# A change to a kernel

A Trainium2 kernel in raw Bass. Each change is traced through the code before it is run; then its result is given, and at the end why.

## The inputs

From the reference program:

~~~python
kernel_name = 'mk_flamingo_gated_d1_seqx_r8_158b79'
~~~

The reference program's inputs, by name, type and shape:

~~~text
x: float32 [4, 256, 256]
ctx_512: float32 [4, 256, 64]
g_xattn: float32 [1]
g_ffn: float32 [1]
L0_xattn_W_k: float32 [64, 64]
L0_xattn_b_k: float32 [64]
L0_xattn_ln_gamma: float32 [256]
L0_xattn_ln_beta: float32 [256]
L0_ffn_gate_weight: float32 [16, 256]
L0_ffn_e_score_correction_bias: float32 [16]
L0_ffn_gate_w: float32 [16, 128, 256]
L0_ffn_up_w: float32 [16, 128, 256]
L0_ffn_down_w: float32 [16, 256, 128]
L0_ffn_sh_gate_w: float32 [256, 256]
L0_ffn_sh_up_w: float32 [256, 256]
L0_ffn_sh_down_w: float32 [256, 256]
~~~

## The kernel

This version passes the check below. Parts that the changes do not touch are left out, as marked.

~~~python
from contextlib import ExitStack
import concourse.bass as bass
from concourse import mybir
F32 = mybir.dt.float32
F32R = mybir.dt.float32r
ALU = mybir.AluOpType
ACT = mybir.ActivationFunctionType
AX = mybir.AxisListType
P = 128
B, S, D = 4, 256, 256
CD = 64
E, FE = 16, 128
FS = 256
GROUPS, TOPK_GROUPS, TOPK = 4, 2, 4
ROUTED_SCALE = 2.5
NT = B * S // P
HALF = 4
HTOK = HALF * P
C = D // P
NSH = FS // P
NF = NSH + E
WCOL = 2 * C * P + D
GU = 2 * C * P
SIM_SCALE = float(D) ** -0.5
LN_EPS, SIM_EPS = 1e-5, 1e-6
PEN = float(2.0 ** 127)
OUT_OF_GROUP = -PEN / 2
WEIGHTED_LAST = (NSH, NSH + 1)
V_GAMMA, V_BETA, V_BIAS, V_GATES = 0, S, 2 * S, 2 * S + E
VROW = 2 * S + E + 2
def build(nc, x, ctxw, vecs, route_w, w_packed, out):
    x_v = x.rearrange("(t p) d -> p t d", p=P)
    out_v = out.rearrange("(t p) d -> p t d", p=P)
    w_v = w_packed.rearrange("n p c -> p n c")
    weight_rows = nc.dram_tensor("weight_rows", (2 * E, HTOK), F32, kind="Internal").ap()
    with ExitStack() as ctx:
        def sb(name, shape, dt=F32):
            return ctx.enter_context(nc.sbuf_tensor(name, shape, dt))
        def sem(name):
            return ctx.enter_context(nc.semaphore(name))
        bank = [ctx.enter_context(nc.psum_tensor(f"bank{i}", [P, 512], F32)) for i in range(8)]
        gate_ps, up_ps = bank[0:2], bank[2:4]
        acc_ps = [bank[4:6], bank[6:8]]
        kv_ps, kvT_ps = bank[4], [bank[5], bank[6], bank[5], bank[5]]
        lnT_ps = [bank[0], bank[1], bank[6], bank[7]]
        qT_ps = [bank[2], bank[3], bank[6], bank[7]]
        sim_ps = [bank[0], bank[1], bank[6], bank[7]]
        hT_ps = [bank[2], bank[3], bank[6], bank[7]]
        logitT_ps, logit_ps = [bank[4], bank[6]], [bank[5], bank[7]]
        first_row_ps = bank[6]
        fin_ps = [bank[4], bank[5], bank[0], bank[1]]
        ident = sb("ident", [P, P])
        before = sb("before", [P, GROUPS, GROUPS])
        zeros = sb("zeros", [P, HTOK], F32R)
        half_neg = sb("half_neg", [P, 2])
        vec = sb("vec", [P, VROW])
        gamma, beta = vec[:, V_GAMMA:V_GAMMA + S], vec[:, V_BETA:V_BETA + S]
        gamma_scaled = sb("gamma_scaled", [P, S])
        gates = sb("gates", [P, 2])
        cw = sb("cw", [CD + 1, B * S + CD])
        gw = sb("gw", [P, C, E])
        gw_parts = sb("gw_parts", [P, C, 2 * E], F32R)
        kv = sb("kv", [P, NT, CD])
        kvT = sb("kvT", [CD, B * S])
        xs = sb("xs", [P, NT, D])
        ln = sb("ln", [P, NT, D])
        lnT = sb("lnT", [P, B, C, S])
        qT = sb("qT", [CD, B, S])
        centred = sb("centred", [P, NT, S])
        logit = sb("logit", [P, NT, S])
        prob = sb("prob", [P, NT, S])
        x1 = sb("x1", [P, NT, D])
        hid = ln
        hT_hi = sb("hT_hi", [P, 2, C, HTOK], F32R)
        hT_lo = sb("hT_lo", [P, 2, C, HTOK], F32R)
        stats = sb("stats", [P, 3, NT, 6])
        meanvar = sb("meanvar", [P, 3, NT, 2])
        var_eps = sb("var_eps", [P, 3, NT])
        rstd = sb("rstd", [P, 3, NT])
        shift = sb("shift", [P, HALF])
        neg_max = sb("neg_max", [P, NT])
        exp_sum = sb("exp_sum", [P, NT])
        exp_rec = sb("exp_rec", [P, NT])
        attn_scale = sb("attn_scale", [P, NT])
# ... lines 85 to 109 left out
        act_hi, act_lo = sb("act_hi", [P, 2, HTOK], F32R), sb("act_lo", [P, 2, HTOK], F32R)
        ffnT = sb("ffnT", [P, 2, C, HTOK])
        x_in = [sem(f"x_in{b}") for b in range(B)]
        ctxw_in, vec_in, gw_in = sem("ctxw_in"), sem("vec_in"), sem("gw_in")
        w_in = [sem(f"w_in{i}") for i in range(2)]
        row_in = [sem(f"row_in{i}") for i in range(2)]
        rows_out = [sem(f"rows_out{c}") for c in range(2)]
        out_done = sem("out_done")
        ident_ready, consts_ready = sem("ident_ready"), sem("consts_ready")
        gates_ready, zeros_ready, warm_done = sem("gates_ready"), sem("zeros_ready"), sem("warm_done")
        kv_done, kvT_done = sem("kv_done"), sem("kvT_done")
        kv_ready, kvT_ready = sem("kv_ready"), sem("kvT_ready")
        dve_order = sem("dve_order")
        var_ready, rstd_ready = sem("var_ready"), sem("rstd_ready")
        def per_batch(name):
            return [sem(f"{name}{b}") for b in range(B)]
        ln_ready, lnT_done, lnT_ready = per_batch("ln_ready"), per_batch("lnT_done"), per_batch("lnT_ready")
        qT_done, qT_ready = per_batch("qT_done"), per_batch("qT_ready")
        sim_done, sim_read = per_batch("sim_done"), per_batch("sim_read")
        logits_ready, scale_ready, x1_ready = per_batch("logits_ready"), per_batch("scale_ready"), per_batch("x1_ready")
        max_ready, exp_ready = per_batch("max_ready"), per_batch("exp_ready")
        hid_ready, hT_done = per_batch("hid_ready"), per_batch("hT_done")
        hThi_ready, hTlo_ready = per_batch("hThi_ready"), per_batch("hTlo_ready")
        scaled_ready, gamma_ready, shift_ready = sem("scaled_ready"), sem("gamma_ready"), sem("shift_ready")
        gwhi_ready, gwlo_ready = sem("gwhi_ready"), sem("gwlo_ready")
        logitT_done, logitT_ready = sem("logitT_done"), sem("logitT_ready")
        logit_done, route_logit_ready, score_ready = sem("logit_done"), sem("route_logit_ready"), sem("score_ready")
# ... lines 137 to 145 left out
        def tiles(b):
            return (2 * b, 2 * b + 1)
        def batch_cols(b):
            return slice(b % 2 * S, (b % 2 + 1) * S)
# ... lines 150 to 153 left out
        def each_step(eng, step, between):
            def straight(first, last):
                for k in range(first, last):
                    step(k, k % 2, k)
                    for piece in between.get(k, ()):
                        piece()
            def loop(first, last):
                with eng.Fori(first // 2, last // 2) as j:
                    for s in range(2):
                        step(2 * j + s, s, first)
            straight(0, NF + 2)
            loop(NF + 2, 2 * NF - 2)
            straight(2 * NF - 2, 2 * NF)
        @block.sync
        def _(sp):
            def load_slice(n, par):
                sp.dma_start(w_raw[:, bass.ds(n, 1), :], w_v[:, bass.ds(n, 1), :]).then_inc(w_in[par], 16)
# ... lines 171 to 173 left out
            def write_rows(h):
                sp.wait_ge(blk_ready, h + 1)
                rows = weight_rows[h * E:(h + 1) * E, :].rearrange("(c n) (t q k) -> c q (n t) k", c=2, q=4, k=32)
                for c in range(2):
                    sp.dma_start(rows[c], w_blk[:, h, 32 * c:32 * c + 32]).then_inc(rows_out[c], 16)
            for b in range(B):
                sp.dma_start(xs[:, 2 * b:2 * b + 2, :], x_v[:, 2 * b:2 * b + 2, :]).then_inc(x_in[b], 16)
            ahead = 8
            for n in range(ahead):
                if n >= 2:
                    sp.wait_ge(w_in[n % 2], 16 * (n // 2))
                load_slice(n, n % 2)
            write_rows(0)
            sp.wait_ge(rows_out[0], 16)
# ... lines 188 to 211 left out
        def _(pool):
# ... lines 213 to 224 left out
            def root(layer, b):
                roots[0] += 1
                pool.wait_ge(var_ready, roots[0])
                t = slice(2 * b, 2 * b + 2)
                nc.gpsimd.tensor_tensor(rstd[:, layer, t], var_eps[:, layer, t], half_neg[:], ALU.pow)\
                  .then_inc(rstd_ready, 1)
# ... lines 231 to 234 left out
            def low_gu(k, n, par):
                low(k, n, par, slice(0, GU), hi_gu, lo_gu)
            def low_d(k, n, par):
                low(k, n, par, slice(GU, WCOL), hi_d, lo_d)
# ... lines 239 to 242 left out
                base = 0 if first + 1 < NF else NF
                if first + 1 < 2 * NF:
                    low_d(k + 1, k + (1 - base), 1 - par)
            for b in range(B):
                root(0, b)
            pool.wait_ge(gwhi_ready, 1)
            nc.gpsimd.tensor_tensor(gw_parts[:, :, E:2 * E], gw[:], gw_parts[:, :, 0:E].bitcast(F32), ALU.subtract)\
              .then_inc(gwlo_ready, 1)
            low_gu(0, 0, 0)
            root(1, 0)
            root(1, 1)
            pool.wait_ge(scaled_ready, 1)
            nc.gpsimd.tensor_tensor(x1[:, 3, :], prob[:, 3, :], xs[:, 3, :], ALU.add).then_inc(x1_ready[1], 1)
            root(2, 0)
            root(2, 1)
            pool.wait_ge(hid_ready[1], 2)
# ... lines 259 to 261 left out
            each_step(pool, step, {2: [lambda: root(1, 3)], 8: [lambda: root(2, 2)], 10: [lambda: root(2, 3)]})
        @block.scalar
        def _(act):
            act.dma_start(cw[:], ctxw).then_inc(ctxw_in, 16)
            act.dma_start(vec[:], vecs.partition_broadcast(P).rearrange("p o v -> p (o v)")).then_inc(vec_in, 16)
            act.dma_start(gw[:], route_w.rearrange("(c p) e -> p c e", p=P)).then_inc(gw_in, 16)
            def high(n, par, cols, done):
                nc.scalar.copy(w_hi[:, par, cols], w_raw[:, bass.ds(n, 1), cols].rearrange("p o c -> p (o c)"))\
                  .then_inc(done, 1)
            def high_gu(k, n, par, landed, free=True):
                if landed is not None:
                    act.wait_ge(w_in[par], landed)
                if free:
                    act.wait_ge(up_done, k - 1)
                high(n, par, slice(0, GU), hi_gu)
            def high_d(k, n, par, free=True):
                if free:
                    act.wait_ge(down_done, k - 1)
                high(n, par, slice(GU, WCOL), hi_d)
            def kvT_copy(b):
                act.wait_ge(kvT_done, b + 1)
                nc.scalar.copy(kvT[:, b * S:(b + 1) * S], kvT_ps[b][0:CD, batch_cols(b)]).then_inc(kvT_ready, 1)
            def kv_copy(h):
                act.wait_ge(kv_done, h + 1)
                nc.scalar.copy(kv[:, HALF * h:HALF * h + HALF, :].rearrange("p t d -> p (t d)"),
                               kv_ps[:, 0:HALF * CD]).then_inc(kv_ready, 1)
            def ln_copy(b):
                act.wait_ge(lnT_done[b], 1)
                nc.scalar.copy(lnT[:, b, :, :].rearrange("p c t -> p (c t)"), lnT_ps[b][:, :])\
                  .then_inc(lnT_ready[b], 1)
            def q_copy(b):
                act.wait_ge(qT_done[b], 1)
                nc.scalar.copy(qT[:, b, :], qT_ps[b][0:CD, 0:S]).then_inc(qT_ready[b], 1)
            def softmax_exp(b):
                act.wait_ge(max_ready[b], 1)
                for t in tiles(b):
                    nc.scalar.activation(prob[:, t, :], logit[:, t, :], ACT.Exp, bias=neg_max[:, t:t + 1],
                                         accum_out=exp_sum[:, t:t + 1]).then_inc(exp_ready[b], 1)
# ... lines 300 to 327 left out
            table_change = {6: lambda: (softmax_exp(2), softmax_exp(3)), 15: lambda: logit_exp(1)}
            kv_copy(0)
            kvT_copy(0)
            kvT_copy(1)
            act.wait_ge(vec_in, 16)
            nc.scalar.activation(gates[:], vec[:, V_GATES:V_GATES + 2], ACT.Tanh).then_inc(gates_ready, 1)
            nc.scalar.activation(gamma_scaled[:], gamma, ACT.Copy, scale=SIM_SCALE).then_inc(gamma_ready, 1)
            act.wait_ge(gw_in, 16)
            nc.scalar.copy(gw_parts[:, :, 0:E], gw[:]).then_inc(gwhi_ready, 1)
            ln_copy(0)
            ln_copy(1)
            q_copy(0)
            high_gu(0, 0, 0, 16, False)
            kv_copy(1)
            q_copy(1)
            kvT_copy(2)
            act.wait_ge(shift_ready, 1)
            for t in range(HALF, NT):
                nc.scalar.activation(ln[:, t, :], xs[:, t, :], ACT.Identity, scale=rstd[:, 0, t:t + 1],
                                     bias=shift[:, t - HALF:t - HALF + 1]).then_inc(ln_ready[t // 2], 1)
            softmax_exp(0)
            kvT_copy(3)
            ln_copy(2)
            ln_copy(3)
            softmax_exp(1)
            q_copy(2)
            q_copy(3)
            act.wait_ge(scale_ready[1], 1)
            nc.scalar.activation(prob[:, 3, :], prob[:, 3, :], ACT.Copy, scale=attn_scale[:, 3:4])\
              .then_inc(scaled_ready, 1)
            high_d(0, 0, 0, False)
            high_gu(1, 1, 1, 16, False)
            hidden_high(0)
# ... lines 361 to 371 left out
        def _(dve):
            order = [0]
            def mark(ins):
                order[0] += 1
                ins.then_inc(dve_order, 1)
                return order[0]
            def link(ins):
                dve.wait_ge(dve_order, mark(ins))
            def mean_var(layer, b, source, scale2, eps):
                marks = [mark(nc.vector.bn_stats(stats[:, layer, t, :], source(t))) for t in tiles(b)]
                for t, stats_done in zip(tiles(b), marks):
                    dve.wait_ge(dve_order, stats_done)
                    ins = nc.vector.bn_aggr(meanvar[:, layer, t, :], stats[:, layer, t, :])
                link(ins)
                ts = slice(2 * b, 2 * b + 2)
                nc.vector.tensor_scalar(var_eps[:, layer, ts], meanvar[:, layer, ts, 1], scale2, eps,
                                        ALU.mult, ALU.add).then_inc(var_ready, 1)
            def normalise(layer, b, n_root, source, dst, ready):
                dve.wait_ge(rstd_ready, n_root)
                for t in tiles(b):
                    nc.vector.tensor_scalar(dst[:, t, :], source[:, t, :], meanvar[:, layer, t, 0:1],
                                            rstd[:, layer, t:t + 1], ALU.subtract, ALU.mult).then_inc(ready[b], 1)
            def x_stats(b):
                dve.wait_ge(x_in[b], 16)
                mean_var(0, b, lambda t: xs[:, t, :], 1.0, LN_EPS)
            def sim_of(b, t):
                return sim_ps[b][:, (t % 2) * S:(t % 2 + 1) * S]
            def sim_stats(b):
                dve.wait_ge(sim_done[b], 1)
                mean_var(1, b, lambda t: sim_of(b, t), SIM_SCALE ** 2, SIM_EPS)
            def sim_centre(b):
                for t in tiles(b):
                    nc.vector.scalar_tensor_tensor(centred[:, t, :], sim_of(b, t), meanvar[:, 1, t, 0:1], gamma_scaled[:],
                                                   ALU.subtract, ALU.mult).then_inc(sim_read[b], 1)
            def sim_logits(b, n_root):
                dve.wait_ge(rstd_ready, n_root)
                dve.wait_ge(sim_read[b], 2)
                for t in tiles(b):
                    ins = nc.vector.scalar_tensor_tensor(logit[:, t, :], centred[:, t, :], rstd[:, 1, t:t + 1], beta,
                                                         ALU.mult, ALU.add)
                link(ins)
                ts = slice(2 * b, 2 * b + 2)
                nc.vector.tensor_reduce(neg_max[:, ts], logit[:, ts, :], AX.X, ALU.max, negate=True)\
                  .then_inc(max_ready[b], 1)
            def attention_scale(b):
                ts = slice(2 * b, 2 * b + 2)
                dve.wait_ge(exp_ready[b], 2)
                link(nc.vector.reciprocal(exp_rec[:, ts], exp_sum[:, ts]))
                nc.vector.tensor_scalar(attn_scale[:, ts], exp_rec[:, ts], gates[:, 0:1], None, ALU.mult)\
                  .then_inc(scale_ready[b], 1)
            def residual(b, ts=None):
                dve.wait_ge(scale_ready[b], 1)
                for t in ts or tiles(b):
                    nc.vector.scalar_tensor_tensor(x1[:, t, :], prob[:, t, :], attn_scale[:, t:t + 1], xs[:, t, :],
                                                   ALU.mult, ALU.add).then_inc(x1_ready[b], 1)
            def x1_stats(b):
                dve.wait_ge(x1_ready[b], 2)
                mean_var(2, b, lambda t: x1[:, t, :], 1.0, LN_EPS)
            def hidden_low(b):
                dve.wait_ge(hThi_ready[b], 1)
                cols = slice(b % 2 * S, (b % 2 + 1) * S)
                nc.vector.tensor_tensor(hT_lo[:, b // 2, :, cols], hT_ps[b][:, :].rearrange("p (c t) -> p c t", c=C),
                                        hT_hi[:, b // 2, :, cols].bitcast(F32), ALU.subtract)\
                  .then_inc(hTlo_ready[b], 1)
# ... lines 436 to 474 left out
            def add_logits(h):
                dve.wait_ge(logit_done, h + 1)
                both = logit_ps[h][:, 0:HALF * 2 * E].rearrange("p (t r e) -> p t e r", r=2, e=E)
                nc.vector.tensor_reduce(route_logit[:, h, :, :], both, AX.X, ALU.add).then_inc(route_logit_ready, 1)
            def score_groups(h):
                dve.wait_ge(score_ready, h + 1)
                bias = vec[:, V_BIAS:V_BIAS + E].unsqueeze(1).to_broadcast([P, HALF, E])
                link(nc.vector.tensor_scalar(inv_score[:, h], inv_score[:, h], 1.0, None, ALU.add))
                link(nc.vector.reciprocal(score[:, HALF * h:HALF * h + HALF, :], inv_score[:, h]))
                link(nc.vector.tensor_tensor(choice[:], score[:, HALF * h:HALF * h + HALF, :], bias, ALU.add))
                nc.vector.tensor_tensor(pairs[:, :, 0:3], member[:, :, 0:3], member[:, :, 1:4], ALU.add)
                nc.vector.tensor_tensor(pairs[:, :, 3:5], member[:, :, 0:2], member[:, :, 2:4], ALU.add)
                link(nc.vector.tensor_tensor(pairs[:, :, 5:6], member[:, :, 0:1], member[:, :, 3:4], ALU.add))
                link(nc.vector.tensor_reduce(gscore[:].rearrange("p t g -> p (t g)"), pairs[:], AX.X, ALU.max))
# ... lines 489 to 531 left out
                nc.vector.scalar_tensor_tensor(own, fin_ps[b][:, :], gates[:, 1:2], own, ALU.mult, ALU.add)\
                  .then_inc(res_ready, 1)
            nc.vector.memset(zeros[:].bitcast(F32), 0.0).then_inc(zeros_ready, 1)
            x_stats(0)
            x_stats(1)
            normalise(0, 0, 1, xs, ln, ln_ready)
            normalise(0, 1, 2, xs, ln, ln_ready)
            x_stats(2)
            x_stats(3)
            dve.wait_ge(gamma_ready, 1)
            sim_stats(0)
            dve.wait_ge(rstd_ready, 4)
            nc.vector.scalar_tensor_tensor(shift[:], meanvar[:, 0, HALF:NT, 0], -1.0, rstd[:, 0, HALF:NT],
                                           ALU.mult, ALU.mult).then_inc(shift_ready, 1)
            sim_centre(0)
            sim_logits(0, 5)
            sim_stats(1)
            sim_centre(1)
            sim_logits(1, 6)
            dve.wait_ge(gates_ready, 1)
            attention_scale(0)
            residual(0)
            attention_scale(1)
            x1_stats(0)
            residual(1, (2,))
            x1_stats(1)
            normalise(2, 0, 7, x1, hid, hid_ready)
            normalise(2, 1, 8, x1, hid, hid_ready)
            hidden_low(0)
            hidden_low(1)
            sim_stats(2)
            sim_centre(2)
            dve.wait_ge(consts_ready, 2 + 2 * GROUPS - 1)
            add_logits(0)
            score_groups(0)
            each_step(dve, step, {
                0: [rank_groups, mask_groups],
                1: [lambda: pick_experts(0)],
                2: [lambda: sim_stats(3), lambda: sim_centre(3)],
                4: [lambda: sim_logits(2, 9)],
                5: [lambda: sim_logits(3, 10)],
                7: [lambda: attention_scale(2), lambda: residual(2)],
                8: [lambda: x1_stats(2)],
                9: [lambda: attention_scale(3), lambda: residual(3)],
                10: [lambda: x1_stats(3)],
                11: [lambda: normalise(2, 2, 11, x1, hid, hid_ready), lambda: normalise(2, 3, 12, x1, hid, hid_ready)],
                12: [lambda: hidden_low(2), lambda: hidden_low(3)],
                14: [lambda: add_logits(1)],
                15: [lambda: score_groups(1), rank_groups],
# ... lines 581 to 588 left out
            result(3)
        @block.tensor
        def _(pe):
            wk = cw[:, B * S:B * S + CD]
            def project(h):
                for t in range(HALF):
                    positions = slice((HALF * h + t) * P, (HALF * h + t + 1) * P)
                    last = nc.tensor.matmul(kv_ps[:, t * CD:(t + 1) * CD], cw[:, positions], wk,
                                            start=True, stop=True)
                last.then_inc(kv_done, 1)
            def project_transposed(b):
                nc.tensor.matmul(kvT_ps[b][0:CD, batch_cols(b)], wk, cw[:, b * S:(b + 1) * S], start=True, stop=True)\
                  .then_inc(kvT_done, 1)
            def transposes(b, dst, source, ready, done):
                for i, t in enumerate(tiles(b)):
                    pe.wait_ge(ready[b], i + 1)
                    for c in range(C):
                        last = nc.tensor.transpose(dst[b][:, c * S + i * P:c * S + (i + 1) * P],
                                                   source[:, t, c * P:(c + 1) * P], ident[:])
                last.then_inc(done[b], 1)
            def query(b):
                pe.wait_ge(lnT_ready[b], 1)
                pe.wait_ge(kv_ready, b // 2 + 1)
                for c in range(C):
                    last = nc.tensor.matmul(qT_ps[b][0:CD, 0:S], kv[:, 2 * b + c, :], lnT[:, b, c, :],
                                            start=(c == 0), stop=(c == C - 1))
                last.then_inc(qT_done[b], 1)
            def similarity(b):
                pe.wait_ge(qT_ready[b], 1)
                pe.wait_ge(kvT_ready, b + 1)
                for i in range(2):
                    last = nc.tensor.matmul(sim_ps[b][:, i * S:(i + 1) * S], qT[:, b, i * P:(i + 1) * P],
                                            kvT[:, b * S:(b + 1) * S], start=True, stop=True)
                last.then_inc(sim_done[b], 1)
            def hidden(b):
                pe.wait_ge(sim_read[b], 2)
                transposes(b, hT_ps, hid, hid_ready, hT_done)
            def route(h):
                for b in (2 * h, 2 * h + 1):
                    pe.wait_ge(hThi_ready[b], 1)
                pe.wait_ge(gwlo_ready, 1)
                pe.wait_ge(kv_ready, 2)
                pe.wait_ge(kvT_ready, B)
                if h == 1:
                    pe.wait_ge(hTlo_ready[2], 1)
# ... lines 634 to 725 left out
            def keep_warm(n, spare):
                for i in range(n):
                    last = nc.tensor.matmul(spare[:, :], zeros[:, 0:P], zeros[:], start=True, stop=True)
                last.then_inc(warm_done, 1)
            pe.wait_ge(zeros_ready, 1)
            keep_warm(10, bank[7])
            pe.wait_ge(ctxw_in, 16)
            project(0)
            project_transposed(0)
            project_transposed(1)
            keep_warm(3, bank[7])
            pe.wait_ge(ident_ready, 2)
            transposes(0, lnT_ps, ln, ln_ready, lnT_done)
            transposes(1, lnT_ps, ln, ln_ready, lnT_done)
            keep_warm(2, bank[7])
            query(0)
            pe.wait_ge(kv_ready, 1)
            project(1)
            similarity(0)
            query(1)
            pe.wait_ge(kvT_ready, 2)
            project_transposed(2)
            similarity(1)
            keep_warm(4, bank[7])
            pe.wait_ge(kvT_ready, 3)
            project_transposed(3)
            for b in (2, 3):
                transposes(b, lnT_ps, ln, ln_ready, lnT_done)
            for b in (2, 3):
                query(b)
            for b in (2, 3):
                similarity(b)
            keep_warm(6, bank[5])
            hidden(0)
            hidden(1)
            first_gate(0)
# ... lines 762 to 771 left out
def kernel(x, ctx_512, g_xattn, g_ffn, L0_xattn_W_k, L0_xattn_b_k, L0_xattn_ln_gamma, L0_xattn_ln_beta,
# ... lines 773 to 777 left out
    def arr(a):
        return np.asarray(a)
# ... lines 780 to 783 left out
        return np.concatenate(parts + [down.transpose(0, 2, 1)], axis=2)
    tokens = B * S
    ctxT = arr(ctx_512).reshape(tokens, CD).T
    ones = np.ones((1, tokens), np.float32)
    wk = np.concatenate([arr(L0_xattn_W_k).T, arr(L0_xattn_b_k).reshape(1, CD)], axis=0)
    sh = slices(arr(L0_ffn_sh_gate_w).reshape(NSH, P, D), arr(L0_ffn_sh_up_w).reshape(NSH, P, D),
                arr(L0_ffn_sh_down_w).reshape(D, NSH, P).transpose(1, 0, 2))
    arrays = {
        "x_in": arr(x).reshape(tokens, D),
        "ctxw_in": np.concatenate([np.concatenate([ctxT, ones], axis=0), wk], axis=1),
        "vecs_in": np.concatenate([arr(a).reshape(-1) for a in (
            L0_xattn_ln_gamma, L0_xattn_ln_beta, L0_ffn_e_score_correction_bias, g_xattn, g_ffn)]).reshape(1, -1),
        "route_in": arr(L0_ffn_gate_weight).T,
# ... lines 797 to 800 left out
    args = [nc.dram_tensor(k, v.shape, F32, kind="ExternalInput").ap() for k, v in arrays.items()]
    out = nc.dram_tensor("out", (tokens, D), F32, kind="ExternalOutput").ap()
# ... lines 803 to 806 left out
~~~

## The check

Each version is built for the chip and then run in the instruction-level simulator with its race detector on. The run must end, and the outputs must be finite and agree with the reference within bounds. A version can fail by a data race, a semaphore race, a deadlock, NaN or inf, wrong values, a read of memory that it has not written, or a refusal by the build. The simulator fills memory that was never written with NaN and refuses most reads of bytes that still belong to an earlier tile.

## Change 1, to the kernel above

~~~diff
--- before.py
+++ after.py
@@ -23,12 +23,13 @@
 GU = 2 * C * P
 SIM_SCALE = float(D) ** -0.5
 LN_EPS, SIM_EPS = 1e-5, 1e-6
+ROW_EPS = SIM_EPS / SIM_SCALE ** 2
 PEN = float(2.0 ** 127)
 OUT_OF_GROUP = -PEN / 2
 WEIGHTED_LAST = (NSH, NSH + 1)
 V_GAMMA, V_BETA, V_BIAS, V_GATES = 0, S, 2 * S, 2 * S + E
 VROW = 2 * S + E + 2
-def build(nc, x, ctxw, vecs, route_w, w_packed, out):
+def build(nc, x, xt, ctxw, vecs, route_w, w_packed, out):
     x_v = x.rearrange("(t p) d -> p t d", p=P)
     out_v = out.rearrange("(t p) d -> p t d", p=P)
     w_v = w_packed.rearrange("n p c -> p n c")
@@ -41,10 +42,8 @@
         bank = [ctx.enter_context(nc.psum_tensor(f"bank{i}", [P, 512], F32)) for i in range(8)]
         gate_ps, up_ps = bank[0:2], bank[2:4]
         acc_ps = [bank[4:6], bank[6:8]]
-        kv_ps, kvT_ps = bank[4], [bank[5], bank[6], bank[5], bank[5]]
-        lnT_ps = [bank[0], bank[1], bank[6], bank[7]]
-        qT_ps = [bank[2], bank[3], bank[6], bank[7]]
-        sim_ps = [bank[0], bank[1], bank[6], bank[7]]
+        kv_ps, kvT_ps, qT_ps = bank[4], [bank[5], bank[5], bank[3], bank[3]], bank[2]
+        sim_ps, scaled_ps = [bank[0], bank[1], bank[6], bank[7]], [bank[6], bank[7]]
         hT_ps = [bank[2], bank[3], bank[6], bank[7]]
         logitT_ps, logit_ps = [bank[4], bank[6]], [bank[5], bank[7]]
         first_row_ps = bank[6]
@@ -55,29 +54,30 @@
         half_neg = sb("half_neg", [P, 2])
         vec = sb("vec", [P, VROW])
         gamma, beta = vec[:, V_GAMMA:V_GAMMA + S], vec[:, V_BETA:V_BETA + S]
-        gamma_scaled = sb("gamma_scaled", [P, S])
         gates = sb("gates", [P, 2])
-        cw = sb("cw", [CD + 1, B * S + CD])
+        cw = sb("cw", [CD + 1, CD + B * S])
+        wk_mean = sb("wk_mean", [CD + 1, CD])
+        ctx_sum = sb("ctx_sum", [CD + 1, B])
         gw = sb("gw", [P, C, E])
         gw_parts = sb("gw_parts", [P, C, 2 * E], F32R)
         kv = sb("kv", [P, NT, CD])
         kvT = sb("kvT", [CD, B * S])
+        kvT_gamma = sb("kvT_gamma", [CD, 2 * S])
         xs = sb("xs", [P, NT, D])
-        ln = sb("ln", [P, NT, D])
-        lnT = sb("lnT", [P, B, C, S])
+        xT = sb("xT", [P, B, C, S])
         qT = sb("qT", [CD, B, S])
-        centred = sb("centred", [P, NT, S])
+        scaled = sb("scaled", [P, HALF, S])
         logit = sb("logit", [P, NT, S])
         prob = sb("prob", [P, NT, S])
         x1 = sb("x1", [P, NT, D])
-        hid = ln
+        hid = sb("hid", [P, NT, D])
         hT_hi = sb("hT_hi", [P, 2, C, HTOK], F32R)
         hT_lo = sb("hT_lo", [P, 2, C, HTOK], F32R)
         stats = sb("stats", [P, 3, NT, 6])
         meanvar = sb("meanvar", [P, 3, NT, 2])
         var_eps = sb("var_eps", [P, 3, NT])
         rstd = sb("rstd", [P, 3, NT])
-        shift = sb("shift", [P, HALF])
+        row_eps = sb("row_eps", [P, NT])
         neg_max = sb("neg_max", [P, NT])
         exp_sum = sb("exp_sum", [P, NT])
         exp_rec = sb("exp_rec", [P, NT])
@@ -110,27 +110,28 @@
         act_hi, act_lo = sb("act_hi", [P, 2, HTOK], F32R), sb("act_lo", [P, 2, HTOK], F32R)
         ffnT = sb("ffnT", [P, 2, C, HTOK])
         x_in = [sem(f"x_in{b}") for b in range(B)]
-        ctxw_in, vec_in, gw_in = sem("ctxw_in"), sem("vec_in"), sem("gw_in")
+        xT_in = [sem(f"xT_in{b}") for b in range(B)]
+        ctx0_in, ctx_in, vec_in, gw_in = sem("ctx0_in"), sem("ctx_in"), sem("vec_in"), sem("gw_in")
         w_in = [sem(f"w_in{i}") for i in range(2)]
         row_in = [sem(f"row_in{i}") for i in range(2)]
         rows_out = [sem(f"rows_out{c}") for c in range(2)]
         out_done = sem("out_done")
         ident_ready, consts_ready = sem("ident_ready"), sem("consts_ready")
         gates_ready, zeros_ready, warm_done = sem("gates_ready"), sem("zeros_ready"), sem("warm_done")
+        wk_mean_ready, ctx_sum_ready = sem("wk_mean_ready"), sem("ctx_sum_ready")
         kv_done, kvT_done = sem("kv_done"), sem("kvT_done")
-        kv_ready, kvT_ready = sem("kv_ready"), sem("kvT_ready")
+        kv_ready, kvT_ready, kvT_gamma_ready = sem("kv_ready"), sem("kvT_ready"), sem("kvT_gamma_ready")
         dve_order = sem("dve_order")
         var_ready, rstd_ready = sem("var_ready"), sem("rstd_ready")
         def per_batch(name):
             return [sem(f"{name}{b}") for b in range(B)]
-        ln_ready, lnT_done, lnT_ready = per_batch("ln_ready"), per_batch("lnT_done"), per_batch("lnT_ready")
         qT_done, qT_ready = per_batch("qT_done"), per_batch("qT_ready")
         sim_done, sim_read = per_batch("sim_done"), per_batch("sim_read")
-        logits_ready, scale_ready, x1_ready = per_batch("logits_ready"), per_batch("scale_ready"), per_batch("x1_ready")
+        scaled_done = sem("scaled_done")
+        scale_ready, x1_ready = per_batch("scale_ready"), per_batch("x1_ready")
         max_ready, exp_ready = per_batch("max_ready"), per_batch("exp_ready")
         hid_ready, hT_done = per_batch("hid_ready"), per_batch("hT_done")
         hThi_ready, hTlo_ready = per_batch("hThi_ready"), per_batch("hTlo_ready")
-        scaled_ready, gamma_ready, shift_ready = sem("scaled_ready"), sem("gamma_ready"), sem("shift_ready")
         gwhi_ready, gwlo_ready = sem("gwhi_ready"), sem("gwlo_ready")
         logitT_done, logitT_ready = sem("logitT_done"), sem("logitT_ready")
         logit_done, route_logit_ready, score_ready = sem("logit_done"), sem("route_logit_ready"), sem("score_ready")
@@ -176,12 +177,23 @@
                 rows = weight_rows[h * E:(h + 1) * E, :].rearrange("(c n) (t q k) -> c q (n t) k", c=2, q=4, k=32)
                 for c in range(2):
                     sp.dma_start(rows[c], w_blk[:, h, 32 * c:32 * c + 32]).then_inc(rows_out[c], 16)
-            for b in range(B):
+            def load_x(b):
                 sp.dma_start(xs[:, 2 * b:2 * b + 2, :], x_v[:, 2 * b:2 * b + 2, :]).then_inc(x_in[b], 16)
+            def load_xT(b):
+                sp.dma_start(xT[:, b, :, :].rearrange("p c t -> p (c t)"), xt[b]).then_inc(xT_in[b], 16)
+            load_xT(0)
+            load_x(0)
+            load_xT(1)
+            load_x(1)
+            load_slice(0, 0)
+            load_xT(2)
+            load_xT(3)
+            load_slice(1, 1)
+            load_x(2)
+            load_x(3)
             ahead = 8
-            for n in range(ahead):
-                if n >= 2:
-                    sp.wait_ge(w_in[n % 2], 16 * (n // 2))
+            for n in range(2, ahead):
+                sp.wait_ge(w_in[n % 2], 16 * (n // 2))
                 load_slice(n, n % 2)
             write_rows(0)
             sp.wait_ge(rows_out[0], 16)
@@ -243,16 +255,12 @@
                 base = 0 if first + 1 < NF else NF
                 if first + 1 < 2 * NF:
                     low_d(k + 1, k + (1 - base), 1 - par)
-            for b in range(B):
-                root(0, b)
             pool.wait_ge(gwhi_ready, 1)
             nc.gpsimd.tensor_tensor(gw_parts[:, :, E:2 * E], gw[:], gw_parts[:, :, 0:E].bitcast(F32), ALU.subtract)\
               .then_inc(gwlo_ready, 1)
             low_gu(0, 0, 0)
             root(1, 0)
             root(1, 1)
-            pool.wait_ge(scaled_ready, 1)
-            nc.gpsimd.tensor_tensor(x1[:, 3, :], prob[:, 3, :], xs[:, 3, :], ALU.add).then_inc(x1_ready[1], 1)
             root(2, 0)
             root(2, 1)
             pool.wait_ge(hid_ready[1], 2)
@@ -262,7 +270,9 @@
             each_step(pool, step, {2: [lambda: root(1, 3)], 8: [lambda: root(2, 2)], 10: [lambda: root(2, 3)]})
         @block.scalar
         def _(act):
-            act.dma_start(cw[:], ctxw).then_inc(ctxw_in, 16)
+            first = CD + S
+            act.dma_start(cw[:, 0:first], ctxw[:, 0:first]).then_inc(ctx0_in, 16)
+            act.dma_start(cw[:, first:CD + B * S], ctxw[:, first:CD + B * S]).then_inc(ctx_in, 16)
             act.dma_start(vec[:], vecs.partition_broadcast(P).rearrange("p o v -> p (o v)")).then_inc(vec_in, 16)
             act.dma_start(gw[:], route_w.rearrange("(c p) e -> p c e", p=P)).then_inc(gw_in, 16)
             def high(n, par, cols, done):
@@ -281,17 +291,13 @@
             def kvT_copy(b):
                 act.wait_ge(kvT_done, b + 1)
                 nc.scalar.copy(kvT[:, b * S:(b + 1) * S], kvT_ps[b][0:CD, batch_cols(b)]).then_inc(kvT_ready, 1)
-            def kv_copy(h):
-                act.wait_ge(kv_done, h + 1)
-                nc.scalar.copy(kv[:, HALF * h:HALF * h + HALF, :].rearrange("p t d -> p (t d)"),
-                               kv_ps[:, 0:HALF * CD]).then_inc(kv_ready, 1)
-            def ln_copy(b):
-                act.wait_ge(lnT_done[b], 1)
-                nc.scalar.copy(lnT[:, b, :, :].rearrange("p c t -> p (c t)"), lnT_ps[b][:, :])\
-                  .then_inc(lnT_ready[b], 1)
+            def kv_copy(b):
+                act.wait_ge(kv_done, b + 1)
+                nc.scalar.copy(kv[:, 2 * b:2 * b + 2, :].rearrange("p t d -> p (t d)"),
+                               kv_ps[:, 2 * b * CD:2 * (b + 1) * CD]).then_inc(kv_ready, 1)
             def q_copy(b):
                 act.wait_ge(qT_done[b], 1)
-                nc.scalar.copy(qT[:, b, :], qT_ps[b][0:CD, 0:S]).then_inc(qT_ready[b], 1)
+                nc.scalar.copy(qT[:, b, :], qT_ps[0:CD, batch_cols(b)]).then_inc(qT_ready[b], 1)
             def softmax_exp(b):
                 act.wait_ge(max_ready[b], 1)
                 for t in tiles(b):
@@ -328,33 +334,23 @@
             table_change = {6: lambda: (softmax_exp(2), softmax_exp(3)), 15: lambda: logit_exp(1)}
             kv_copy(0)
             kvT_copy(0)
+            q_copy(0)
+            kv_copy(1)
             kvT_copy(1)
             act.wait_ge(vec_in, 16)
             nc.scalar.activation(gates[:], vec[:, V_GATES:V_GATES + 2], ACT.Tanh).then_inc(gates_ready, 1)
-            nc.scalar.activation(gamma_scaled[:], gamma, ACT.Copy, scale=SIM_SCALE).then_inc(gamma_ready, 1)
+            q_copy(1)
             act.wait_ge(gw_in, 16)
             nc.scalar.copy(gw_parts[:, :, 0:E], gw[:]).then_inc(gwhi_ready, 1)
-            ln_copy(0)
-            ln_copy(1)
-            q_copy(0)
             high_gu(0, 0, 0, 16, False)
-            kv_copy(1)
-            q_copy(1)
+            kv_copy(2)
             kvT_copy(2)
-            act.wait_ge(shift_ready, 1)
-            for t in range(HALF, NT):
-                nc.scalar.activation(ln[:, t, :], xs[:, t, :], ACT.Identity, scale=rstd[:, 0, t:t + 1],
-                                     bias=shift[:, t - HALF:t - HALF + 1]).then_inc(ln_ready[t // 2], 1)
+            kv_copy(3)
+            kvT_copy(3)
             softmax_exp(0)
-            kvT_copy(3)
-            ln_copy(2)
-            ln_copy(3)
-            softmax_exp(1)
             q_copy(2)
             q_copy(3)
-            act.wait_ge(scale_ready[1], 1)
-            nc.scalar.activation(prob[:, 3, :], prob[:, 3, :], ACT.Copy, scale=attn_scale[:, 3:4])\
-              .then_inc(scaled_ready, 1)
+            softmax_exp(1)
             high_d(0, 0, 0, False)
             high_gu(1, 1, 1, 16, False)
             hidden_high(0)
@@ -377,15 +373,20 @@
                 return order[0]
             def link(ins):
                 dve.wait_ge(dve_order, mark(ins))
-            def mean_var(layer, b, source, scale2, eps):
+            def mean_var(layer, b, source):
                 marks = [mark(nc.vector.bn_stats(stats[:, layer, t, :], source(t))) for t in tiles(b)]
                 for t, stats_done in zip(tiles(b), marks):
                     dve.wait_ge(dve_order, stats_done)
                     ins = nc.vector.bn_aggr(meanvar[:, layer, t, :], stats[:, layer, t, :])
                 link(ins)
-                ts = slice(2 * b, 2 * b + 2)
-                nc.vector.tensor_scalar(var_eps[:, layer, ts], meanvar[:, layer, ts, 1], scale2, eps,
-                                        ALU.mult, ALU.add).then_inc(var_ready, 1)
+                return slice(2 * b, 2 * b + 2)
+            def context_sum(b):
+                nc.vector.tensor_reduce(ctx_sum[:, b:b + 1], cw[:, CD + b * S:CD + (b + 1) * S], AX.X, ALU.add)\
+                  .then_inc(ctx_sum_ready, 1)
+            def keys_gamma(b):
+                dve.wait_ge(kvT_done, b + 1)
+                nc.vector.tensor_tensor(kvT_gamma[:, b * S:(b + 1) * S], kvT_ps[b][0:CD, batch_cols(b)],
+                                        gamma[0:CD, :], ALU.mult).then_inc(kvT_gamma_ready, 1)
             def normalise(layer, b, n_root, source, dst, ready):
                 dve.wait_ge(rstd_ready, n_root)
                 for t in tiles(b):
@@ -393,23 +394,36 @@
                                             rstd[:, layer, t:t + 1], ALU.subtract, ALU.mult).then_inc(ready[b], 1)
             def x_stats(b):
                 dve.wait_ge(x_in[b], 16)
-                mean_var(0, b, lambda t: xs[:, t, :], 1.0, LN_EPS)
-            def sim_of(b, t):
-                return sim_ps[b][:, (t % 2) * S:(t % 2 + 1) * S]
+                ts = mean_var(0, b, lambda t: xs[:, t, :])
+                link(nc.vector.tensor_scalar(row_eps[:, ts], meanvar[:, 0, ts, 1], ROW_EPS, ROW_EPS * LN_EPS,
+                                             ALU.mult, ALU.add))
+            def columns(ps, t):
+                return ps[:, (t % 2) * S:(t % 2 + 1) * S]
             def sim_stats(b):
                 dve.wait_ge(sim_done[b], 1)
-                mean_var(1, b, lambda t: sim_of(b, t), SIM_SCALE ** 2, SIM_EPS)
-            def sim_centre(b):
+                ts = mean_var(1, b, lambda t: columns(sim_ps[b], t))
+                nc.vector.tensor_tensor(var_eps[:, 1, ts], meanvar[:, 1, ts, 1], row_eps[:, ts], ALU.add)\
+                  .then_inc(var_ready, 1)
+            def sim_scale(b):
                 for t in tiles(b):
-                    nc.vector.scalar_tensor_tensor(centred[:, t, :], sim_of(b, t), meanvar[:, 1, t, 0:1], gamma_scaled[:],
-                                                   ALU.subtract, ALU.mult).then_inc(sim_read[b], 1)
+                    nc.vector.tensor_tensor(scaled[:, t - HALF, :], columns(sim_ps[b], t), gamma, ALU.mult)\
+                      .then_inc(sim_read[b], 1)
             def sim_logits(b, n_root):
+                if b < 2:
+                    dve.wait_ge(scaled_done, b + 1)
+                else:
+                    dve.wait_ge(sim_read[b], 2)
                 dve.wait_ge(rstd_ready, n_root)
-                dve.wait_ge(sim_read[b], 2)
                 for t in tiles(b):
-                    ins = nc.vector.scalar_tensor_tensor(logit[:, t, :], centred[:, t, :], rstd[:, 1, t:t + 1], beta,
+                    of = columns(scaled_ps[b], t) if b < 2 else scaled[:, t - HALF, :]
+                    ins = nc.vector.scalar_tensor_tensor(logit[:, t, :], of, rstd[:, 1, t:t + 1], beta,
                                                          ALU.mult, ALU.add)
-                link(ins)
+                    if b < 2:
+                        ins.then_inc(sim_read[b], 1)
+                if b < 2:
+                    dve.wait_ge(sim_read[b], 2)
+                else:
+                    link(ins)
                 ts = slice(2 * b, 2 * b + 2)
                 nc.vector.tensor_reduce(neg_max[:, ts], logit[:, ts, :], AX.X, ALU.max, negate=True)\
                   .then_inc(max_ready[b], 1)
@@ -419,14 +433,16 @@
                 link(nc.vector.reciprocal(exp_rec[:, ts], exp_sum[:, ts]))
                 nc.vector.tensor_scalar(attn_scale[:, ts], exp_rec[:, ts], gates[:, 0:1], None, ALU.mult)\
                   .then_inc(scale_ready[b], 1)
-            def residual(b, ts=None):
+            def residual(b):
                 dve.wait_ge(scale_ready[b], 1)
-                for t in ts or tiles(b):
+                for t in tiles(b):
                     nc.vector.scalar_tensor_tensor(x1[:, t, :], prob[:, t, :], attn_scale[:, t:t + 1], xs[:, t, :],
                                                    ALU.mult, ALU.add).then_inc(x1_ready[b], 1)
             def x1_stats(b):
                 dve.wait_ge(x1_ready[b], 2)
-                mean_var(2, b, lambda t: x1[:, t, :], 1.0, LN_EPS)
+                ts = mean_var(2, b, lambda t: x1[:, t, :])
+                nc.vector.tensor_scalar(var_eps[:, 2, ts], meanvar[:, 2, ts, 1], LN_EPS, None, ALU.add)\
+                  .then_inc(var_ready, 1)
             def hidden_low(b):
                 dve.wait_ge(hThi_ready[b], 1)
                 cols = slice(b % 2 * S, (b % 2 + 1) * S)
@@ -532,49 +548,51 @@
                 nc.vector.scalar_tensor_tensor(own, fin_ps[b][:, :], gates[:, 1:2], own, ALU.mult, ALU.add)\
                   .then_inc(res_ready, 1)
             nc.vector.memset(zeros[:].bitcast(F32), 0.0).then_inc(zeros_ready, 1)
+            dve.wait_ge(ctx0_in, 16)
+            nc.vector.tensor_scalar(wk_mean[:], cw[:, 0:CD], -1.0 / S, None, ALU.mult).then_inc(wk_mean_ready, 1)
+            context_sum(0)
+            dve.wait_ge(ctx_in, 16)
+            context_sum(1)
             x_stats(0)
+            dve.wait_ge(vec_in, 16)
+            keys_gamma(0)
+            sim_stats(0)
+            keys_gamma(1)
             x_stats(1)
-            normalise(0, 0, 1, xs, ln, ln_ready)
-            normalise(0, 1, 2, xs, ln, ln_ready)
-            x_stats(2)
-            x_stats(3)
-            dve.wait_ge(gamma_ready, 1)
-            sim_stats(0)
-            dve.wait_ge(rstd_ready, 4)
-            nc.vector.scalar_tensor_tensor(shift[:], meanvar[:, 0, HALF:NT, 0], -1.0, rstd[:, 0, HALF:NT],
-                                           ALU.mult, ALU.mult).then_inc(shift_ready, 1)
-            sim_centre(0)
-            sim_logits(0, 5)
+            context_sum(2)
+            context_sum(3)
+            sim_logits(0, 1)
             sim_stats(1)
-            sim_centre(1)
-            sim_logits(1, 6)
             dve.wait_ge(gates_ready, 1)
             attention_scale(0)
             residual(0)
+            x1_stats(0)
+            sim_logits(1, 2)
+            normalise(2, 0, 3, x1, hid, hid_ready)
             attention_scale(1)
-            x1_stats(0)
-            residual(1, (2,))
+            residual(1)
             x1_stats(1)
-            normalise(2, 0, 7, x1, hid, hid_ready)
-            normalise(2, 1, 8, x1, hid, hid_ready)
             hidden_low(0)
+            normalise(2, 1, 4, x1, hid, hid_ready)
+            x_stats(2)
             hidden_low(1)
             sim_stats(2)
-            sim_centre(2)
+            sim_scale(2)
+            x_stats(3)
             dve.wait_ge(consts_ready, 2 + 2 * GROUPS - 1)
             add_logits(0)
             score_groups(0)
             each_step(dve, step, {
                 0: [rank_groups, mask_groups],
                 1: [lambda: pick_experts(0)],
-                2: [lambda: sim_stats(3), lambda: sim_centre(3)],
-                4: [lambda: sim_logits(2, 9)],
-                5: [lambda: sim_logits(3, 10)],
+                2: [lambda: sim_stats(3), lambda: sim_scale(3)],
+                4: [lambda: sim_logits(2, 5)],
+                5: [lambda: sim_logits(3, 6)],
                 7: [lambda: attention_scale(2), lambda: residual(2)],
                 8: [lambda: x1_stats(2)],
                 9: [lambda: attention_scale(3), lambda: residual(3)],
                 10: [lambda: x1_stats(3)],
-                11: [lambda: normalise(2, 2, 11, x1, hid, hid_ready), lambda: normalise(2, 3, 12, x1, hid, hid_ready)],
+                11: [lambda: normalise(2, 2, 7, x1, hid, hid_ready), lambda: normalise(2, 3, 8, x1, hid, hid_ready)],
                 12: [lambda: hidden_low(2), lambda: hidden_low(3)],
                 14: [lambda: add_logits(1)],
                 15: [lambda: score_groups(1), rank_groups],
@@ -589,16 +607,23 @@
             result(3)
         @block.tensor
         def _(pe):
-            wk = cw[:, B * S:B * S + CD]
-            def project(h):
-                for t in range(HALF):
-                    positions = slice((HALF * h + t) * P, (HALF * h + t + 1) * P)
-                    last = nc.tensor.matmul(kv_ps[:, t * CD:(t + 1) * CD], cw[:, positions], wk,
-                                            start=True, stop=True)
+            wk = cw[:, 0:CD]
+            def context(b):
+                return cw[:, CD + b * S:CD + (b + 1) * S]
+            def project(b):
+                pe.wait_ge(ctx_sum_ready, b + 1)
+                for t in tiles(b):
+                    own = kv_ps[:, t * CD:(t + 1) * CD]
+                    nc.tensor.matmul(own, context(b)[:, t % 2 * P:(t % 2 + 1) * P], wk, start=True, stop=False,
+                                     skip_group_check=True)
+                    last = nc.tensor.matmul(own, ctx_sum[:, b:b + 1].to_broadcast([CD + 1, P]), wk_mean[:],
+                                            start=False, stop=True, skip_group_check=True)
                 last.then_inc(kv_done, 1)
             def project_transposed(b):
-                nc.tensor.matmul(kvT_ps[b][0:CD, batch_cols(b)], wk, cw[:, b * S:(b + 1) * S], start=True, stop=True)\
-                  .then_inc(kvT_done, 1)
+                own = kvT_ps[b][0:CD, batch_cols(b)]
+                nc.tensor.matmul(own, wk, context(b), start=True, stop=False, skip_group_check=True)
+                nc.tensor.matmul(own, wk_mean[:], ctx_sum[:, b:b + 1].to_broadcast([CD + 1, S]), start=False, stop=True,
+                                 skip_group_check=True).then_inc(kvT_done, 1)
             def transposes(b, dst, source, ready, done):
                 for i, t in enumerate(tiles(b)):
                     pe.wait_ge(ready[b], i + 1)
@@ -607,11 +632,11 @@
                                                    source[:, t, c * P:(c + 1) * P], ident[:])
                 last.then_inc(done[b], 1)
             def query(b):
-                pe.wait_ge(lnT_ready[b], 1)
-                pe.wait_ge(kv_ready, b // 2 + 1)
+                pe.wait_ge(xT_in[b], 16)
+                pe.wait_ge(kv_ready, b + 1)
                 for c in range(C):
-                    last = nc.tensor.matmul(qT_ps[b][0:CD, 0:S], kv[:, 2 * b + c, :], lnT[:, b, c, :],
-                                            start=(c == 0), stop=(c == C - 1))
+                    last = nc.tensor.matmul(qT_ps[0:CD, batch_cols(b)], kv[:, 2 * b + c, :], xT[:, b, c, :],
+                                            start=(c == 0), stop=(c == C - 1), skip_group_check=True)
                 last.then_inc(qT_done[b], 1)
             def similarity(b):
                 pe.wait_ge(qT_ready[b], 1)
@@ -620,6 +645,12 @@
                     last = nc.tensor.matmul(sim_ps[b][:, i * S:(i + 1) * S], qT[:, b, i * P:(i + 1) * P],
                                             kvT[:, b * S:(b + 1) * S], start=True, stop=True)
                 last.then_inc(sim_done[b], 1)
+            def similarity_gamma(b):
+                pe.wait_ge(kvT_gamma_ready, b + 1)
+                for i in range(2):
+                    last = nc.tensor.matmul(scaled_ps[b][:, i * S:(i + 1) * S], qT[:, b, i * P:(i + 1) * P],
+                                            kvT_gamma[:, b * S:(b + 1) * S], start=True, stop=True)
+                last.then_inc(scaled_done, 1)
             def hidden(b):
                 pe.wait_ge(sim_read[b], 2)
                 transposes(b, hT_ps, hid, hid_ready, hT_done)
@@ -627,7 +658,7 @@
                 for b in (2 * h, 2 * h + 1):
                     pe.wait_ge(hThi_ready[b], 1)
                 pe.wait_ge(gwlo_ready, 1)
-                pe.wait_ge(kv_ready, 2)
+                pe.wait_ge(kv_ready, B)
                 pe.wait_ge(kvT_ready, B)
                 if h == 1:
                     pe.wait_ge(hTlo_ready[2], 1)
@@ -728,34 +759,33 @@
                     last = nc.tensor.matmul(spare[:, :], zeros[:, 0:P], zeros[:], start=True, stop=True)
                 last.then_inc(warm_done, 1)
             pe.wait_ge(zeros_ready, 1)
-            keep_warm(10, bank[7])
-            pe.wait_ge(ctxw_in, 16)
+            keep_warm(8, bank[7])
+            pe.wait_ge(ctx0_in, 16)
+            pe.wait_ge(wk_mean_ready, 1)
             project(0)
             project_transposed(0)
-            project_transposed(1)
-            keep_warm(3, bank[7])
-            pe.wait_ge(ident_ready, 2)
-            transposes(0, lnT_ps, ln, ln_ready, lnT_done)
-            transposes(1, lnT_ps, ln, ln_ready, lnT_done)
-            keep_warm(2, bank[7])
+            keep_warm(1, bank[7])
             query(0)
-            pe.wait_ge(kv_ready, 1)
+            pe.wait_ge(ctx_in, 16)
             project(1)
             similarity(0)
+            project_transposed(1)
             query(1)
-            pe.wait_ge(kvT_ready, 2)
-            project_transposed(2)
+            similarity_gamma(0)
             similarity(1)
-            keep_warm(4, bank[7])
-            pe.wait_ge(kvT_ready, 3)
-            project_transposed(3)
+            similarity_gamma(1)
+            keep_warm(2, bank[3])
             for b in (2, 3):
-                transposes(b, lnT_ps, ln, ln_ready, lnT_done)
+                project(b)
+                project_transposed(b)
             for b in (2, 3):
+                pe.wait_ge(qT_ready[b - 2], 1)
                 query(b)
             for b in (2, 3):
+                pe.wait_ge(sim_read[b - 2], 2)
                 similarity(b)
-            keep_warm(6, bank[5])
+            keep_warm(2, bank[3])
+            pe.wait_ge(ident_ready, 2)
             hidden(0)
             hidden(1)
             first_gate(0)
@@ -784,13 +814,15 @@
         return np.concatenate(parts + [down.transpose(0, 2, 1)], axis=2)
     tokens = B * S
     ctxT = arr(ctx_512).reshape(tokens, CD).T
+    xT = arr(x).transpose(0, 2, 1).reshape(B, C, P, S).transpose(0, 2, 1, 3).reshape(B, P, C * S)
     ones = np.ones((1, tokens), np.float32)
     wk = np.concatenate([arr(L0_xattn_W_k).T, arr(L0_xattn_b_k).reshape(1, CD)], axis=0)
     sh = slices(arr(L0_ffn_sh_gate_w).reshape(NSH, P, D), arr(L0_ffn_sh_up_w).reshape(NSH, P, D),
                 arr(L0_ffn_sh_down_w).reshape(D, NSH, P).transpose(1, 0, 2))
     arrays = {
         "x_in": arr(x).reshape(tokens, D),
-        "ctxw_in": np.concatenate([np.concatenate([ctxT, ones], axis=0), wk], axis=1),
+        "xt_in": xT,
+        "ctxw_in": np.concatenate([wk, np.concatenate([ctxT, ones], axis=0)], axis=1),
         "vecs_in": np.concatenate([arr(a).reshape(-1) for a in (
             L0_xattn_ln_gamma, L0_xattn_ln_beta, L0_ffn_e_score_correction_bias, g_xattn, g_ffn)]).reshape(1, -1),
         "route_in": arr(L0_ffn_gate_weight).T,
~~~

### Trace

1. The diff, hunk by hunk.
- Constants and signature: `ROW_EPS`, and a new input `xt`.
- Banks: `kv_ps` stays bank 4. `kvT_ps` becomes banks 5, 5, 3, 3. `qT_ps` becomes bank 2 alone. `sim_ps` is 0, 1, 6, 7, `scaled_ps` is 6, 7, and `lnT_ps` goes.
- SBUF: `ln`, `lnT`, `centred`, `gamma_scaled` and `shift` go. `wk_mean`, `ctx_sum`, `kvT_gamma`, `xT`, `scaled`, `row_eps` and a separate `hid` come.
- Semaphores: `xT_in`, `ctx0_in`, `ctx_in`, `wk_mean_ready`, `ctx_sum_ready`, `kvT_gamma_ready` and `scaled_done` come. `ctxw_in` and the `ln*`, `logits_ready`, `scaled_ready`, `gamma_ready` and `shift_ready` families go.
- SP: loads reordered, `xT` loads added. Pool: `root(0, b)` and the `x1[:, 3, :]` add go.
- ACT: `cw` arrives in two DMAs; copies are per batch and reordered.
- DVE: new sums, `keys_gamma`, `sim_scale`, and root numbers 1 to 8.
- PE: two-matmul projections, `similarity_gamma`, a new order. Host: `xT`, and `wk` moved first.

2. Algebra. `wk_mean` is -wk/S, and `ctx_sum` sums 256 context columns, so the second matmul subtracts the mean over positions from `kv` and `kvT`. The query contracts x with centred rows, which removes x's row mean. Centred keys make each similarity row mean zero. With raw variance v, the normalised row is raw/sqrt(v + SIM_EPS/SIM_SCALE² · (var + LN_EPS)). `ROW_EPS, ROW_EPS * LN_EPS` with mult then add gives exactly that second term. The ones row sums to S, so the bias cancels as it should. On the host, `xT` becomes [B, P, C*S], and `kv[:, 2 * b + c, :]` meets `xT[:, b, c, :]` at position c*128+p. Values agree.

3. New operands before first read. `wk_mean` and `ctx_sum(0)` read `cw` columns 0:320 after `dve.wait_ge(ctx0_in, 16)`; later columns follow `ctx_in`. PE waits `wk_mean_ready`, and each `project(b)` waits `ctx_sum_ready, b + 1`. `xT` is guarded by `xT_in[b]`, gamma by `vec_in` on DVE. `scaled[:, t - HALF, :]` is used only for t = 4..7, giving 0..3. `row_eps` is linked inside `x_stats(b)`, and each precedes `sim_stats(b)`. All written in time.

4. Root counts. DVE increments `var_ready` in the order sim 0, sim 1, x1 0, x1 1, sim 2, sim 3, x1 2, x1 3. Printed Pool roots run (1,0), (1,1), (2,0), (2,1), later (1,3), (2,2), (2,3); `root(1, 2)` would fall in left-out lines, as before. Waits 1, 2, 3, 4, 5, 6, 7, 8 match those positions.

5. Could the engines lock? PE `query(0)` needs `kv_copy(0)`; ACT gets it first. ACT `kvT_copy(1)` needs `project_transposed(1)`, which follows `similarity(0)`, needing only `q_copy(0)` and `kvT_copy(0)`, both earlier on ACT. DVE `sim_stats(0)` sits before `keys_gamma(1)`, and PE `similarity(0)` needs nothing from it. `softmax_exp(0)` follows `kvT_copy(3)`, which needs `ctx_sum_ready` 4, issued before `sim_logits(0, 1)`. `similarity(2)` needs `sim_read[0]` = 2 from `sim_logits(0)`. No printed cycle. `warm_done` now receives four printed increments instead of five; no printed line waits on it.

6. Accumulation groups. In `project`, each 64-column slice opens with start=True and its start=False partner follows at once before the next opening. Clearing the bank's bits at the next opening therefore breaks no open group. `project_transposed` and `query` are likewise sequential on PE.

7. Reuse of banks 6 and 7. Does `similarity(2)` overwrite `scaled_ps[0]` early? `pe.wait_ge(sim_read[b - 2], 2)` counts both `sim_logits` reads of that bank, so it is ordered. `hidden(0)` writes bank 2 after `similarity(3)` waited on `qT_ready[3]`. Bank 3 is likewise free after `kvT_ready` 4.

8. Same-bank access, first half: bank 5. After `kvT_done` = 1, ACT runs `kvT_copy(0)` and DVE runs `keys_gamma(0)`, both reading columns 0:256 on partitions 0 to 63. Does anything order the two? `keys_gamma` has only `dve.wait_ge(kvT_done, b + 1)`, and `kvT_copy` the same on ACT. Nothing does. The Trainium skill's PSUM page states that two engines on one bank and quadrant collide, reads against reads included, and that disjoint columns do not help.

9. Bank 5 again, with a writer. PE issues `project_transposed(1)` into columns 256:512 after `similarity(0)`. That waited on `qT_ready[0]` and `kvT_ready` 1, which covers ACT's copy. DVE's `keys_gamma(0)` is held back by `x_in[0]` and `vec_in`, and PE has no wait on `kvT_gamma_ready` before `similarity_gamma(0)`, two calls later. A PE write and a DVE read of bank 5 are therefore unordered.

10. Second half. `project(2)`, `project_transposed(2)`, `project(3)`, `project_transposed(3)` run with only `ctx_sum_ready` waits, which DVE raises without reference to ACT's copies of batches 2 and 3. ACT's `kv_copy(2)` reads bank 4 columns 256:384 after `kv_done` 3, while `project(3)` writes columns 384:512. `kvT_copy(2)` reads bank 3 columns 0:256 while `project_transposed(3)` writes 256:512. Then `query(3)` writes bank 2 columns 256:512 with waits on `qT_ready[1]`, `xT_in[3]` and `kv_ready` 4; `q_copy(2)` raises `qT_ready[2]`, which only the later `similarity(2)` awaits. By bytes these are disjoint; by bank they are not ordered.

11. Does bank granularity matter to this code? The earlier version put `pe.wait_ge(kvT_ready, 3)` before `project_transposed(3)`, although batches 2 and 3 already used disjoint columns of bank 5. That wait protects a bank rather than bytes, and the change drops it. The check names a PSUM bank conflict as a data race.

12. Byte-level accesses elsewhere are ordered: `kvT_gamma` by `kvT_gamma_ready`, `x1` by `x1_ready`, `logit` by `sim_read` or `link`. SBUF shrinks. No illegal operand stands out; each VectorE instruction takes one PSUM tensor at most.

13. Weighing. The values, counts and progress hold. Several same-bank pairs have no ordering, met first at bank 5 between `keys_gamma(0)` and ACT's copy or PE's `project_transposed(1)`. The remaining doubt is whether the detector works by bank or by byte; by byte the version would stand. The forecast is a data race as a PSUM bank conflict.

Verdict before the run: it fails with a data race (chance of passing: 42 in 100).

### Result

The version failed with a data race.

~~~text
PsumBankConflict: PSUM bank conflict (core 0): Activation READ(bank5) and the earlier DVE READ(bank5) both use PSUM bank 5, partitions 0-31, and nothing orders them: the earlier instruction is DVE instruction #10 and engine Activation is only synchronized with DVE instructions through #3.
Prior Instruction I-699 : DVE TensorTensor wait:S[kvT_done]>=1 out=[dt.float32@kvT_gamma_set:[[512, 64], [1, 256]]] in=[dt.float32@bank5_set:[[512, 64], [1, 256]], dt.float32@vec_set:[[530, 64], [1, 256]]] op=AluOpType.mult  update:S[kvT_gamma_ready]++1
Current Instruction I-391 : ACT TensorCopy wait:S[kvT_done]>=1 out=[dt.float32@kvT_set:[[1024, 64], [1, 256]]] in=[dt.float32@bank5_set:[[512, 64], [1, 256]]]  update:S[kvT_ready]++1
~~~

## Trying a fix

Steps 8 and 9 found it: I-699, `keys_gamma(0)` on DVE, and I-391, `kvT_copy(0)` on Activation, share only `kvT_done` >= 1 on bank 5. A repair can order both reads, then `project_transposed(1)`; here step 10's banks 4, 3 and 2 get waits too.

~~~diff
--- before.py
+++ after.py
@@ -385,5 +385,5 @@
                   .then_inc(ctx_sum_ready, 1)
             def keys_gamma(b):
-                dve.wait_ge(kvT_done, b + 1)
+                dve.wait_ge(kvT_ready, b + 1)
                 nc.vector.tensor_tensor(kvT_gamma[:, b * S:(b + 1) * S], kvT_ps[b][0:CD, batch_cols(b)],
                                         gamma[0:CD, :], ALU.mult).then_inc(kvT_gamma_ready, 1)
@@ -770,4 +770,5 @@
             project(1)
             similarity(0)
+            pe.wait_ge(kvT_gamma_ready, 1)
             project_transposed(1)
             query(1)
@@ -777,8 +778,10 @@
             keep_warm(2, bank[3])
             for b in (2, 3):
+                pe.wait_ge(kv_ready, b)
                 project(b)
+                pe.wait_ge(kvT_ready, b)
                 project_transposed(b)
             for b in (2, 3):
-                pe.wait_ge(qT_ready[b - 2], 1)
+                pe.wait_ge(qT_ready[b - 1], 1)
                 query(b)
             for b in (2, 3):
~~~

`keys_gamma` now follows the copy, and each later PE write into banks 5, 4, 3 and 2 follows the last read there. The new risk is a cycle, but every awaited copy precedes its dependants: `q_copy(2)` needs `softmax_exp(0)`, which needs `sim_logits(0, 1)`, and that needs only PE work before `query(3)`. No count changes. A conflict in left-out lines or a numeric fault could still show, so a pass is likely but not certain. Chance of passing: 85 in 100.

The patched version passed the check.

The run confirms that the patched version passes; it was not run on a chip. The patch cures the fault. The three hunks ran together, so none is proven alone, and the waits before `project(2)` and `project_transposed(2)`, like the wait on `qT_ready[1]` before `query(2)`, repeat order already there. Given up are the overlap of both bank 5 reads, an early `query(3)`, now behind `q_copy(2)`, and an early `project_transposed(1)`, `project(3)` and `project_transposed(3)`, now behind `keys_gamma(0)`, `kv_copy(2)` and `kvT_copy(2)`. Another place is a wait on `kvT_gamma_ready` in `kvT_copy` for batches 0 and 1.

## Why change 1 failed

The rule is that two engines may not use one bank and quadrant at once, reads against reads included. The Trainium skill's PSUM page states it. In the first kernel the printed code has only ACT reading what `project_transposed` writes to the `kvT_ps` tensors, and PE's waits on `kvT_ready` kept its later writes behind those copies.

A chip could be harmed as well: by that page, overlapping ScalarE and VectorE reads raise an error and mostly return wrong data. Whether these two reads overlap in time on a chip is not run.

The trace in hindsight. Step 8 decided it, naming the exact pair, bank and missing order. One sentence of step 11 is false: the check as printed lists a data race but names no PSUM bank conflict; only the result shows that such a conflict is counted as one. On the doubt in step 13, the message speaks of bank and partitions, and read against read is enough; both reads cover the same columns, so that run does not show a pair on disjoint columns.

Steps 9 and 10 named further unordered pairs that no message shows. The patched version orders them all: `project_transposed(1)` waits for `kvT_gamma_ready` 1, `project(3)` for `kv_ready` 3, `project_transposed(3)` for `kvT_ready` 3 and `query(3)` for `qT_ready[2]`. Its pass does not show that any of these waits was needed by itself. Step 4 rested on left-out lines for `root(1, 2)`, and step 5 for `warm_done`.

To carry over. When a change gives a second engine an access to a PSUM bank that another engine also uses, check that something orders the two wherever they share a bank and quadrant, even if both only read or their columns are disjoint.
